# A change to a kernel

A Trainium2 kernel in raw Bass. Each change is traced through the code before it is run; then its result is given, and at the end why.

## The inputs

From the reference program:

~~~python
kernel_name = 'mk_recurrent_d2_jaxref_r8_859c8b'
~~~

The reference program's inputs, by name, type and shape:

~~~text
L0_attn_x: float32 [2, 1024, 256]
L0_attn_Wqk: float32 [256, 256]
L0_attn_bqk: float32 [256]
L0_attn_Wv: float32 [256, 256]
L0_attn_bv: float32 [256]
L0_attn_Wu: float32 [256, 256]
L0_attn_bu: float32 [256]
L0_attn_Wo: float32 [256, 256]
L0_attn_bo: float32 [256]
L0_attn_ln_g: float32 [256]
L0_attn_ln_b: float32 [256]
L0_ffn_norm_w: float32 [256]
L0_ffn_gate_w: float32 [32, 256]
L0_ffn_w13: float32 [32, 256, 256]
L0_ffn_w2: float32 [32, 128, 256]
L0_ffn_shared_gate_w: float32 [256, 128]
L0_ffn_shared_up_w: float32 [256, 128]
L0_ffn_shared_down_w: float32 [128, 256]
L1_attn_W_xproj: float32 [160, 256]
L1_attn_W_dt: float32 [256, 128]
L1_attn_b_dt: float32 [256]
L1_attn_A_log: float32 [256, 16]
L1_attn_D_param: float32 [256]
L1_ffn_sw1: float32 [341, 256]
L1_ffn_sw2: float32 [256, 341]
L1_ffn_sw3: float32 [341, 256]
L1_ffn_ew1: float32 [8, 341, 256]
L1_ffn_ew2: float32 [8, 256, 341]
L1_ffn_ew3: float32 [8, 341, 256]
L1_ffn_wr: float32 [8, 256]
~~~

## The kernel

This version passes the check below. Parts that the changes do not touch are left out, as marked.

~~~python
from contextlib import ExitStack
import concourse.bass as bass
from concourse import mybir
F32 = mybir.dt.float32
BF16 = mybir.dt.bfloat16
I32 = mybir.dt.int32
U32 = mybir.dt.uint32
ALU = mybir.AluOpType
ACT = mybir.ActivationFunctionType
AX_X = mybir.AxisListType.X
P = 128
D = 256
KD = D // P
BATCH, SEQ = 2, 1024
TOK = BATCH * SEQ
NT = TOK // P
HEAD = 16
E0, K0 = 32, 4
CAP0 = 2 * TOK * K0 // E0
I0 = 128
E1, K1 = 8, 2
H1 = D * 4 // 3
HB = -(-H1 // 3)
H1P = 3 * HB
N_STATE = 16
# ... lines 26 to 35 left out
TILES0 = NT + R0
TILES1 = NT + R1
# ... lines 38 to 43 left out
def later(t, k):
    assert isinstance(t, int) or t.min_val >= k, (t.min_val, k)
    return not isinstance(t, int) or t >= k
def pipeline(eng, n, unroll, *stages, pause=None):
    peel = 1 if min(lead for lead, _ in stages) >= 0 else 2
    def step(i, c):
        for lead, f in stages:
            if not isinstance(i, int) or 0 <= i + lead < n:
                f(i + lead, (c + lead) % unroll)
    for i in range(-max(lead for lead, _ in stages), peel * unroll):
        step(i, i)
    last = n - unroll
    cut = pause[0] // unroll if pause else peel
    for lo, hi in ((peel, cut), (cut, last // unroll)):
        if hi > lo:
            with eng.Fori(lo, hi, 1) as block:
                for c in range(unroll):
                    step(block * unroll + c, c)
        if pause and lo == peel:
            pause[1]()
    for i in range(last, n - min(lead for lead, _ in stages)):
        step(i, i)
def two_layers(nc, x, w_qvu, b_qvu, w_o, rows4, gate0, moe0, moe1, w_xproj, w_dt, per_channel, wr, out):
    rows0 = rows1 = nc.dram_tensor("rows", [TILES0 * P, D], F32, kind="Internal").ap()
    outs0 = nc.dram_tensor("outs0", [TILES0 * P, D], F32, kind="Internal").ap()
    outs1 = nc.dram_tensor("outs1", [TILES1 * P, D], F32, kind="Internal").ap()
    with ExitStack() as ctx:
        def sb(name, shape, dt=F32):
            return ctx.enter_context(nc.sbuf_tensor(name, shape, dt))
        def sem(name):
            return ctx.enter_context(nc.semaphore(name))
        class Area:
            def __init__(self, tensor, at=0):
                self.tensor, self.at = tensor, at
            def take(self, *shape, dt=F32, parts=P):
                n = 1
                for s in shape:
                    n *= s
                floats = n if dt in (F32, I32, U32) else n // 2
                v = self.tensor[0:parts, self.at:self.at + floats]
                self.at += floats
                if dt != F32:
                    v = v.bitcast(dt)
                if len(shape) == 2:
                    v = v.rearrange("p (a b) -> p a b", a=shape[0])
                if len(shape) == 3:
                    v = v.rearrange("p (a b c) -> p a b c", a=shape[0], b=shape[1])
                return v
        W = sb("W", [P, SLOTS0 * WIDTH0])
        X = sb("X", [P, NT, D])
        AR_H = sb("AR_H", [P, NT * D])
        AR_T = sb("AR_T", [P, NT * D])
        AR_U = sb("AR_U", [P, NT * D])
        R = sb("R", [P, 6144])
        H = AR_H[:, :].rearrange("p (t d) -> p t d", t=NT)
        U = AR_U[:, :].rearrange("p (t d) -> p t d", t=NT)
        XT = AR_T[:, :].rearrange("p (k n) -> p k n", k=KD)
        DELTA = AR_H[:, :].rearrange("p (k n) -> p k n", k=KD)
        DU = AR_U[:, :].rearrange("p (k n) -> p k n", k=KD)
        MB = Area(sb("MB", [P, 1024 + 512 + 2 * H1P + 2 * 3 * P + 1024]))
        ROWS = MB.take(4, D)
        ROWS_T = MB.take(2, D)
# ... lines 106 to 113 stand in the diff
        PICK = CO.take(2 * N_STATE, dt=BF16)
        IOTA_E = CO.take(E0)
        IOTA_T = CO.take(R0)
        STEPS = CO.take(NT)
        WEIGHT = CO.take(NT, K0)
        SLOT_IN = CO.take(K0, NT, dt=I32)
        SLOT_OUT = CO.take(K0, NT, dt=I32)
        W_AT = CO.take(TILES0 + 4, dt=I32)
        STAT = CO.take(4, 6)
        AGGR = CO.take(4, 2)
        MEAN_VAR = CO.take(NT, 2)
        RSTD = CO.take(NT)
        TOTAL = CO.take(NT)
        RRMS = CO.take(NT)
        A_NEG = CO.take(KD, N_STATE)
        B_DT = CO.take(KD)
        D_SKIP = CO.take(KD)
        VARS = CO.take(2, 4)
# ... lines 132 to 138 stand in the diff
        GATE0 = RA.take(KD, E0)
        B_QVU = RA.take(3 * D)
        ROW4 = RA.take(4, D)
        B_O, LN_G, LN_B, NORM_W = (ROW4[:, i, :] for i in range(4))
        TOP = RA.take(NT, 8)
        TOP_ID = RA.take(NT, 8, dt=U32)
        TOP_IDF = RA.take(NT, 8)
        XN_S = RA.take(2, D)
        H_S = RA.take(2, D)
        HT_S = RA.take(2, D)
        SMALL = RA.take(5, E0)
# ... lines 150 to 160 stand in the diff
        SMALL1 = RC.take(5, E1)
        RT1 = RC.at
        assert RC.at + 2 * NT * E1 + 2 * NT * E1 <= 6144
        RS = Area(R)
        C_SB = RS.take(2, SEQ)
        DA = RS.take(2, SEQ)
        Z = RS.take(2, SEQ)
        RD = Area(R)
        DELTA_R = RD.take(TOK)
        BC = RD.take(TOK)
        BC_HI = RD.take(TOK, dt=BF16)
        assert RD.at <= 6144
        WA = Area(W, LATE0 * WIDTH0)
# ... lines 174 to 183 left out
        RT0 = WA.at
        assert RT0 + R0 * (E0 + 1) <= SLOTS0 * WIDTH0
        WB = Area(W, SLOTS1 * WIDTH1)
        XN1 = WB.take(NT, D)
        W_DT = WB.take(D)
        W_XP = WB.take(KD, RANK + 96)
        WR = WB.take(KD, E1)
        BC3 = WB.take(TOK, dt=BF16)
        assert WB.at <= SLOTS0 * WIDTH0
        PS = ctx.enter_context(nc.psum_tensor("PS", [P, 8, 512], F32))
        MIX_BANKS = ({"rows": (0, 5), "up": (1, 2), "hid": 3, "outs": (4, 6)},
                     {"rows": (0, 0), "up": (1, 1), "hid": 3, "outs": (4, 4)})
# ... lines 196 to 199 left out
        consts_ready, consts_cleared = sem("consts_ready"), sem("consts_cleared")
        rows_copied, h_stored = sem("rows_copied"), sem("h_stored")
        v_step = sem("v_step")
        h_ready, turned0, evac0, logits0 = sem("h_ready"), sem("turned0"), sem("evac0"), sem("logits0")
        st_a, st_b, st_c, xn_s_done = sem("st_a"), sem("st_b"), sem("st_c"), sem("xn_s_done")
        class Routing:
            def __init__(self, n):
# ... lines 207 to 209 left out
                self.slots, self.experts = sem(f"slots{n}"), sem(f"experts{n}")
                self.scattered = sem(f"scattered{n}")
        r0, r1 = Routing(0), Routing(1)
# ... lines 213 to 218 left out
        class Mixture:
            def __init__(self, n):
                self.loaded = [sem(f"m{n}_loaded{i}") for i in range(2)]
                self.stored = [sem(f"m{n}_stored{i}") for i in range(2)]
                self.turned = sem(f"m{n}_turned")
                self.rows_t = sem(f"m{n}_rows_t")
                self.hidden = sem(f"m{n}_hidden")
                self.tanh = sem(f"m{n}_tanh")
# ... lines 227 to 229 left out
                self.hid_t = sem(f"m{n}_hid_t")
                self.down = sem(f"m{n}_down")
                self.outs = sem(f"m{n}_outs")
        m0, m1 = Mixture(0), Mixture(1)
        class Combine:
# ... lines 235 to 245 stand in the diff
                    self.logits = sem("c0_logits")
                else:
                    self.y_staged = sem("c1_y_staged")
                    self.y_rows = sem("c1_y_rows")
        c0, c1 = Combine(0), Combine(1)
        w1_loaded, small1_loaded, xn1_stored, out_stored = sem("w1_loaded"), sem("small1_loaded"), sem("xn1_stored"), sem("out_stored")
        xz_ready, dr_ready, bc_copied, bc_step, bc3_ready = sem("xz_ready"), sem("dr_ready"), sem("bc_copied"), sem("bc_step"), sem("bc3_ready")
# ... lines 253 to 257 left out
        def tiles_of(dram, t, n):
            return dram[bass.ds(t * P, n * P), :].rearrange("(j p) d -> p j d", p=P)
        @block.sync
        def _(sp):
            sp.dma_start(X[:, :, :], x).then_inc(x_loaded, 16)
# ... lines 263 to 275 left out
            def run_mixture(m, rows, outs, tiles, first_ready, routed_ready):
                def load(t, c):
                    if later(t, 4):
                        sp.wait_ge(m.turned, t - 2)
                    sp.dma_start(ROWS[:, c:c + 2, :], tiles_of(rows, t, 2)).then_inc(m.loaded[c // 2], 16)
                def store(t, c):
                    sp.wait_ge(m.outs, t + 2)
                    sp.dma_start(tiles_of(outs, t, 2), OUTS[:, c:c + 2, :]).then_inc(m.stored[c // 2], 16)
# ... lines 284 to 300 left out
            def combine(c, outs, between):
                for i in range(0, 2):
                    sp.dma_start(GOT[:, i, 0, :], outs[i * P:(i + 1) * P, :]).then_inc(c.shared[i], 16)
                between(0)
                with sp.Fori(1, NT // 2, 1) as b:
                    for i in range(2):
                        sp.wait_ge(c.acc, 2 * b + (i - 1))
                        sp.dma_start(GOT[:, i, 0, :], outs[bass.ds((2 * b + i) * P, P), :]).then_inc(c.shared[i], 16)
                    between(b)
            def load_w1(slot):
                at = bass.ds(slot * WIDTH1, WIDTH1)
                sp.dma_start(W[:, at], moe1[:, at]).then_inc(w1_loaded, 16)
            def first0():
                sp.wait_ge(h_stored, 16)
            def routed0():
                sp.wait_ge(zero_filled, 16 * R0 // 4)
                sp.wait_ge(r0.scattered, 16 * NT * K0)
                sp.wait_ge(h_stored, 16)
            run_mixture(m0, rows0, outs0, TILES0, first0, routed0)
            sp.wait_ge(m0.down, TILES0)
            sp.dma_start(W_DT, w_dt).then_inc(small1_loaded, 16)
            sp.dma_start(W_XP, w_xproj).then_inc(small1_loaded, 16)
            sp.dma_start(WR, wr).then_inc(small1_loaded, 16)
# ... lines 324 to 326 left out
            for i in range(2):
                sp.wait_ge(m0.stored[i], 4 * TILES0)
            combine(c0, outs0, load_w1)
            for slot in range(NT // 2, SLOTS1):
                load_w1(slot)
            sp.wait_ge(c0.xn, NT)
            sp.dma_start(tiles_of(rows1, 0, NT), XN1).then_inc(xn1_stored, 16)
            def first1():
                sp.wait_ge(xn1_stored, 16)
            def routed1():
                sp.wait_ge(r1.scattered, 16 * NT * K1)
            run_mixture(m1, rows1, outs1, TILES1, first1, routed1)
            sp.wait_ge(y_added, UNITS)
            for i in range(2):
                sp.wait_ge(m1.stored[i], 4 * TILES1)
            combine(c1, outs1, lambda b: None)
            for g in range(4):
                sp.wait_ge(c1.x, 4 * g + 4)
                sp.dma_start(out[:, 4 * g:4 * g + 4, :], X[:, 4 * g:4 * g + 4, :]).then_inc(out_stored, 16)
            sp.wait_ge(out_stored, 64)
        @block.gpsimd
# ... lines 348 to 353 stand in the diff
            pool.memset(EPS_COL, EPS_LN)
            pool.memset(W_AT[0:1, :], 0)
# ... lines 356 to 361 stand in the diff
            v = BLOCKS.rearrange("p (b j) -> p b j", j=HEAD)
            pool.affine_select(out=v, in_=v, compare_op=ALU.is_ge, fill=0.0, base=0,
                               pattern=[[-HEAD, P // HEAD], [0, HEAD]], channel_multiplier=1).then_inc(consts_cleared, 1)
            pool.wait_ge(consts_cleared, 2)
            for q in range(3):
                w = PICK[32 * q:32 * q + 32, :]
                pool.affine_select(out=w, in_=w, compare_op=ALU.not_equal, fill=1.0, base=0,
                                   pattern=[[-1, 2 * N_STATE]], channel_multiplier=1).then_inc(consts_cleared, 1)
                pool.wait_ge(consts_cleared, 3 + q)
            pool.affine_select(out=v, in_=v, compare_op=ALU.is_ge, fill=0.0, base=HEAD - 1,
                               pattern=[[HEAD, P // HEAD], [0, HEAD]], channel_multiplier=-1)
            pool.iota(IOTA_E, pattern=[[1, E0]], base=0, channel_multiplier=0, allow_small_or_imprecise_dtypes=True)
            pool.iota(IOTA_T, pattern=[[1, R0]], base=0, channel_multiplier=0, allow_small_or_imprecise_dtypes=True)
            pool.iota(STEPS, pattern=[[P, NT]], base=0, channel_multiplier=0,
                      allow_small_or_imprecise_dtypes=True).then_inc(consts_ready, 1)
            def keep_h(t, c):
                pool.wait_ge(h_ready, t + 1)
                pool.wait_ge(consts_ready, 1)
                pool.tensor_copy(H[:, bass.ds(t, 1), :], H_S[:, c:c + 1, :]).then_inc(rows_copied, 1)
            pipeline(pool, NT, 2, (0, keep_h))
            def scatter(src, rows, choices, tiles, done):
                for t in range(NT):
                    for k in range(choices):
                        pool.indirect_dma_start(
                            out=rows, out_offset=bass.IndirectOffsetOnAxis(ap=SLOT_IN[:, k, t:t + 1], axis=0),
                            in_=src[:, t, :], in_offset=None,
                            bounds_check=tiles * P - 1, oob_is_err=False).then_inc(done, 16)
            pool.wait_ge(r0.slots, 1)
            pool.wait_ge(zero_filled, 16 * R0 // 4)
# ... lines 391 to 404 stand in the diff
            pool.wait_ge(r1.slots, 1)
            pool.wait_ge(c0.xn, NT)
            scatter(XN1, rows1, K1, TILES1, r1.scattered)
            def times_c(u, c):
                pool.wait_ge(scanned, u + 1)
                pool.wait_ge(c_copied, u + 2 - c % 2)
                pool.tensor_tensor(Z[:, c % 2, :], Z[:, c % 2, :], C_SB[:, c // 2, :], ALU.mult).then_inc(hc_ready, 1)
            pipeline(pool, UNITS, 4, (0, times_c))
            pool.wait_ge(y_added, UNITS)
            for i in range(2):
                pool.wait_ge(m1.stored[i], 4 * TILES1)
            gather(c1, outs1, K1)
        def mixture_outs(eng, m):
            bank = MIX_BANKS[m is m1]
            def copy_outs(t, c):
                eng.wait_ge(m.down, t + 1)
                if later(t, 4):
                    eng.wait_ge(m.stored[c // 2], 4 * t - 4 * c)
                src = PS[:, bank["outs"][c % 2], 0:D]
                copy = eng.tensor_copy(OUTS[:, c, :], src) if m is m0 else eng.copy(OUTS[:, c, :], src)
                copy.then_inc(m.outs, 1)
            return copy_outs
        def mixture_scalar(act, m, hidden, blocks, part):
            bank = MIX_BANKS[m is m1]
            def copy_rows_t(t, c):
                act.wait_ge(m.turned, t + 1)
                if later(t, 2):
                    act.wait_ge(m.hidden, t - 1)
                act.copy(ROWS_T[:, c % 2, :], PS[:, bank["rows"][c % 2], 0:D]).then_inc(m.rows_t, 1)
            def tanh(t, c):
                act.wait_ge(m.hidden, t + 1)
                if later(t, 2):
                    act.wait_ge(m.hid_turned, t - 1)
                act.activation(HID[:, c % 2, 0:hidden], PS[:, bank["up"][c % 2], 0:hidden], ACT.Tanh,
                               scale=0.5).then_inc(m.tanh, 1)
            def copy_hid_t(t, c):
                act.wait_ge(m.hid_turned, t + 1)
                if later(t, 2):
                    act.wait_ge(m.down, t - 1)
                act.copy(HID_T[0:part, c % 2, 0:blocks * P], PS[0:part, bank["hid"], 0:blocks * P]).then_inc(m.hid_t, 1)
            return copy_rows_t, tanh, copy_hid_t
        @block.scalar
        def _(act):
# ... lines 448 to 455 left out
            def softmax(r, top, choices):
                act.wait_ge(r.diff, 1)
                act.activation(WEIGHT[:, :, 0:choices], WEIGHT[:, :, 0:choices], ACT.Exp).then_inc(r.exps, 1)
            softmax(r0, TOP, K0)
            def stage_xt(t, c):
                if later(t, 2):
                    act.wait_ge(qvu_ready, t - 1)
                act.wait_ge(evac0, NT)
                act.copy(XT_S[:, c, :].rearrange("p (k n) -> p k n", k=KD),
                         XT[:, :, bass.ds(t * P, P)]).then_inc(xt_staged, 1)
            def tables(t, c):
                act.wait_ge(pre_ready, t + 1)
                if later(t, 2):
                    act.wait_ge(qv_ready, t - 1)
                act.activation(TH[:, c, :], PRE[:, c, D:3 * D], ACT.Tanh, scale=0.5)
                act.activation(ELU[:, c, :], ELU[:, c, :], ACT.Exp).then_inc(th_ready, 1)
            def save_qt(t, c):
# ... lines 473 to 475 left out
                act.copy(XT[:, :, bass.ds(t * P, P)],
                         PS[:, 6 + c, 0:D].rearrange("p (k n) -> p k n", k=KD)).then_inc(qt_saved, 1)
            pipeline(act, NT, 2, (2, stage_xt), (0, tables), (-1, save_qt))
            def stage_qt(t, c):
                if later(t, 2):
                    act.wait_ge(o_ready, t - 1)
                act.wait_ge(qt_saved, NT)
                act.copy(QT_S[:, c, :].rearrange("p (k n) -> p k n", k=KD),
                         XT[:, :, bass.ds(t * P, P)]).then_inc(qt_staged, 1)
            def copy_zt(t, c):
                act.wait_ge(z_turned, t + 1)
                if later(t, 2):
# ... lines 488 to 491 left out
                act.activation(STAT[:, 2 + c, 2:3], STAT[:, 2 + c, 1:2], ACT.Sqrt, bias=EPS_COL).then_inc(o_dev, 1)
            pipeline(act, NT, 2, (2, stage_qt), (1, deviation), (0, copy_zt))
            rows_t, tanh, hid_t = mixture_scalar(act, m0, I0, 1, P)
            pipeline(act, TILES0, UNROLL, (2, rows_t), (1, tanh), (0, hid_t))
            def tanh_acc(cm, t, i):
# ... lines 497 to 503 stand in the diff
                    act.wait_ge(c0.logits, t - 1)
# ... lines 505 to 511 stand in the diff
            for j in range(4):
                act.wait_ge(xz_ready, j + 1)
                act.wait_ge(r1.slots, 1)
                act.copy(DELTA_R[:, 512 * j:512 * j + 512], PS[:, j % 2, :])
                act.copy(BC[0:96, 512 * j:512 * j + 512], PS[0:96, 2 + j % 2, :]).then_inc(dr_ready, 1)
            for k in range(KD):
                for j in range(4):
                    n = 4 * k + j
                    act.wait_ge(dl_max, n + 1)
                    part = DU[:, k, 512 * j:512 * j + 512]
                    act.activation(part, PS[:, 4 + n % 4, :], ACT.Abs, bias=B_DT[:, k:k + 1]).then_inc(act_step, 1)
                    act.wait_ge(act_step, n + 1)
                    act.activation(part, part, ACT.Exp, scale=-1.0).then_inc(dl_exp, 1)
# ... lines 525 to 527 left out
            def copy_c(u, c):
                act.wait_ge(c_spread, u + 1)
                if later(u, 4):
# ... lines 531 to 533 left out
            def decay(u, c):
                act.wait_ge(a_ready, 1)
                act.wait_ge(du_ready, 1)
                if later(u, 2):
                    act.wait_ge(scanned, u - 1)
                n = (u - c) // 4
                act.activation(DA[:, c % 2, :], DELTA[:, c % 2, (c // 2) * SEQ:(c // 2 + 1) * SEQ], ACT.Exp,
                               scale=A_NEG[:, c % 2, bass.ds(n, 1)]).then_inc(da_ready, 1)
            rows_t, tanh, hid_t = mixture_scalar(act, m1, H1P, 3, HB)
            copy_outs = mixture_outs(act, m1)
            pipeline(act, TILES1, UNROLL, (2, rows_t), (1, decay), (1, tanh), (0, hid_t), (2, copy_c), (-1, copy_outs))
            for u in range(TILES1, UNITS):
                copy_c(u, u % 4)
                decay(u, u % 4)
            def stage_y(t, i):
                if later(t, 2):
                    act.wait_ge(c1.y_rows, t - 1)
# ... lines 551 to 557 stand in the diff
                dve.wait_ge(m.tanh, t + 1)
                hid = HID[:, c % 2, 0:scale_cols]
                dve.scalar_tensor_tensor(out=hid, in0=hid, scalar=1.0, in1=PS[:, bank["up"][c % 2], 0:scale_cols],
                                         op0=ALU.add, op1=ALU.mult).then_inc(m.half, 1)
                dve.wait_ge(m.half, t + 1)
                dve.tensor_tensor(hid, hid, up(c), ALU.mult).then_inc(m.gated, 1)
            return gate
        @block.vector
        def _(dve):
            steps = [0]
            def link(ins):
                steps[0] += 1
                ins.then_inc(v_step, 1)
# ... lines 571 to 573 left out
            def chain(sem, start):
                n = [0]
                def then(ins):
                    n[0] += 1
                    ins.then_inc(sem, 1)
                    dve.wait_ge(consts_ready, 1)
                    dve.wait_ge(sem, start + n[0])
                return then, n
            def rsqrt(then, y, v, tmp):
                then(dve.tensor_scalar(y.bitcast(I32), v.bitcast(I32), 1, None, ALU.logical_shift_right))
                then(dve.tensor_scalar(y.bitcast(I32), y.bitcast(I32), -1.0, float(0x5f3759df), ALU.mult, ALU.add))
                for _ in range(3):
                    then(dve.tensor_tensor(tmp, y, y, ALU.mult))
                    then(dve.tensor_tensor(tmp, tmp, v, ALU.mult))
                    then(dve.tensor_scalar(tmp, tmp, -0.5, 1.5, ALU.mult, ALU.add))
                    then(dve.tensor_tensor(y, y, tmp, ALU.mult))
            def move(out, src):
                return dve.tensor_scalar(out, src, 1.0, None, ALU.mult)
            NORM_STEPS = 19
            def norms(g, c):
                four = bass.ds(4 * g, 4)
                then, n = chain(st_c, NORM_STEPS * g)
                for j in range(4):
                    dve.bn_stats(STAT[:, j, :], X[:, 4 * g + j, :]).then_inc(st_a, 1)
                dve.wait_ge(consts_ready, 1)
# ... lines 599 to 612 left out
                for j in range(4):
# ... lines 614 to 617 left out
                    dve.tensor_scalar(XN_S[:, j % 2, :], X[:, t, :], MEAN_VAR[:, t, 0:1], RSTD[:, bass.ds(t, 1)],
                                      ALU.subtract, ALU.mult).then_inc(xn_s_done, 1)
                    dve.wait_ge(xn_s_done, t + 1)
                    dve.scalar_tensor_tensor(out=H_S[:, j % 2, :], in0=XN_S[:, j % 2, :], scalar=RRMS[:, bass.ds(t, 1)],
                                             in1=NORM_W, op0=ALU.mult, op1=ALU.mult).then_inc(h_ready, 1)
            for g in range(NT // 4):
                norms(g, 0)
            def routing(r, logits, logits_ready, experts, choices, cap, routed, top, top_id, top_idf, small, area,
                        rank, count, width):
                dve.wait_ge(logits_ready, NT)
                def pick(t):
                    dve.max(top[:, t, :], logits[:, t * experts:(t + 1) * experts]).then_inc(r.top, 1)
                    dve.wait_ge(r.top, t + 1)
                    dve.max_index(top_id[:, t, :], top[:, t, :],
                                  logits[:, t * experts:(t + 1) * experts]).then_inc(r.top_id, 1)
# ... lines 633 to 641 left out
                dve.tensor_tensor(w, top[:, :, 0:choices], top[:, :, 0:1].broadcast_to([P, NT, choices]),
                                  ALU.subtract).then_inc(r.diff, 1)
# ... lines 644 to 655 left out
                else:
                    dve.tensor_tensor(mask3, chosen[:, 0, :, :], chosen[:, 1, :, :], ALU.add).then_inc(r.mask, 1)
# ... lines 658 to 664 left out
                counts, tiles, ends, start, ones = (small[:, i, :] for i in range(5))
# ... lines 666 to 700 left out
                dve.tensor_tensor(past, IOTA_T[0:1, 0:routed, None].broadcast_to([1, routed, experts]),
                                  ends[0:1, None, :].broadcast_to([1, routed, experts]), ALU.is_ge).then_inc(r.slots, 1)
                dve.wait_ge(r.slots, 1)
# ... lines 704 to 706 left out
                dve.tensor_scalar(W_AT[0:1, 1 + NT:1 + NT + routed], which, float(width), None, ALU.mult).then_inc(r.experts, 1)
            dve.wait_ge(consts_ready, 1)
# ... lines 709 to 711 left out
            dve.wait_ge(r0.experts, 1)
# ... lines 713 to 721 left out
            def make_qvu(t, c):
# ... lines 723 to 725 left out
                dve.scalar_tensor_tensor(out=Q_S[:, c, :], in0=PRE[:, c, 0:D], scalar=0.0, in1=ELU[:, c, :],
                                         op0=ALU.max, op1=ALU.add).then_inc(elu_step, 1)
# ... lines 728 to 732 left out
                dve.tensor_scalar(Q_S[:, c, :], Q_S[:, c, :], -1.0, None, ALU.add).then_inc(qv_ready, 1)
                if isinstance(t, int) and t % (NT // BATCH) == NT // BATCH - 1:
                    keep_heads(t // (NT // BATCH))
            def keep_heads(b):
                dve.wait_ge(kv_added, (b + 1) * NT // BATCH)
                for k in range(KD):
                    last = dve.tensor_tensor(KV[:, b * KD + k, :], PS[:, 4 + k, 0:P], BLOCKS, ALU.mult)
                last.then_inc(kv_ready, 1)
            half = NT // BATCH
            for b in range(BATCH):
                pipeline(dve, half, 2, (1, lambda t, c: bias_qvu(t + b * half, c)),
                         (0, lambda t, c: make_qvu(t + b * half, c)))
            def stats_o(t, c):
                dve.wait_ge(o_ready, t + 1)
                if later(t, 2):
                    dve.wait_ge(z_step, 4 * t - 4)
                dve.bn_stats(STAT[:, c, :], PS[:, c, 0:D]).then_inc(o_sums, 1)
                dve.wait_ge(consts_ready, 1)
                dve.wait_ge(o_sums, t + 1)
                dve.bn_aggr(STAT[:, 2 + c, 0:2], STAT[:, c, :]).then_inc(o_stats, 1)
            def normed(t, c):
                dve.wait_ge(o_dev, t + 1)
                if later(t, 2):
# ... lines 756 to 760 left out
                then(dve.tensor_scalar(z, o, STAT[:, 2 + c, 0:1], STAT[:, 2 + c, 2:3], ALU.subtract, ALU.mult))
                then(dve.tensor_tensor(z, z, LN_G, ALU.mult))
                then(dve.tensor_tensor(z, z, LN_B, ALU.add))
                dve.scalar_tensor_tensor(out=z, in0=z, scalar=0.5, in1=U[:, t, :], op0=ALU.mult, op1=ALU.mult)\
                    .then_inc(z_ready, 1)
            def make_s(t, c):
                dve.wait_ge(wo_done, t + 1)
                dve.wait_ge(z_ready, t + 1)
                dve.tensor_tensor(U[:, t, :], PS[:, 4 + c, 0:D], B_O, ALU.add).then_inc(s_ready, 1)
            pipeline(dve, NT, 2, (1, stats_o), (0, normed), (-1, make_s))
            dve.wait_ge(zero_filled, 16 * R0 // 4)
# ... lines 772 to 805 stand in the diff
                dve.wait_ge(sg_done, t + 1)
                dve.scalar_tensor_tensor(out=X[:, t, :], in0=TANH[:, i, :], scalar=0.5, in1=X[:, t, :],
                                         op0=ALU.mult, op1=ALU.add).then_inc(cm.x, 1)
            xn1_made, n1, n1_sums = sem("xn1_made"), sem("n1"), sem("n1_sums")
            GROUP_STEPS = 1 + 1 + 14 + 1
            def norm1(t, i):
# ... lines 812 to 815 left out
                dve.wait_ge(consts_ready, 1)
                dve.wait_ge(c0.x, t + 1)
                for j in range(4):
                    last = dve.bn_stats(STAT[:, j, :], X[:, first + j, :])
                last.then_inc(n1_sums, 4)
                dve.wait_ge(consts_ready, 1)
# ... lines 822 to 824 left out
                then(last)
                move(MEAN_VAR[:, bass.ds(first, 4), :], AGGR)
                then(dve.tensor_scalar(VARS[:, 0, :], AGGR[:, :, 1], EPS_LN, None, ALU.add))
                rsqrt(then, ROOTS[:, 0, :], VARS[:, 0, :], PRODS[:, 0, :])
                then(move(RSTD[:, bass.ds(first, 4)], ROOTS[:, 0, :]))
# ... lines 830 to 842 stand in the diff
            dve.wait_ge(a_exp, 1)
            dve.tensor_scalar(A_NEG, A_NEG, -1.0, None, ALU.mult).then_inc(a_ready, 1)
            routing(r1, PS[:, 7, :], c0.logits, E1, K1, TOK, R1, TOP1, TOP1_ID, TOP1_IDF, SMALL1, (R, RT1),
                    PS[:, 6, 0:NT * E1], PS[:, 5, 0:E1], WIDTH1)
            for q in range(3):
# ... lines 848 to 851 left out
                ins = dve.tensor_copy(part, BC_HI[32 * q:32 * q + 32, :])
                if q < 2:
                    link(dve.tensor_tensor(BC[0:96, :], BC[0:96, :], BC_HI[0:96, :], ALU.subtract))
                else:
                    ins.then_inc(bc3_ready, 1)
            for k in range(KD):
                for j in range(4):
                    n = 4 * k + j
                    dve.wait_ge(dl_psum, n + 1)
                    dve.tensor_scalar(DELTA[:, k, 512 * j:512 * j + 512], PS[:, 4 + n % 4, :], B_DT[:, k:k + 1], 0.0,
                                      ALU.add, ALU.max).then_inc(dl_max, 1)
            for k in range(KD):
                dve.wait_ge(dl_exp, 4 * (k + 1))
                dve.tensor_scalar(DU[:, k, :], DU[:, k, :], 1.0, None, ALU.add).then_inc(dl_step, 1)
            for k in range(KD):
                dve.wait_ge(dl_ln, k + 1)
                link(dve.tensor_tensor(DELTA[:, k, :], DELTA[:, k, :], DU[:, k, :], ALU.add))
                link(dve.tensor_tensor(DU[:, k, :], DELTA[:, k, :], XT[:, k, :], ALU.mult))
                ins = dve.tensor_scalar(XT[:, k, :], XT[:, k, :], D_SKIP[:, k:k + 1], None, ALU.mult)
            ins.then_inc(du_ready, 1)
            dve.wait_ge(du_ready, 1)
            def input_b(u, c):
                dve.wait_ge(b_spread, u + 2 - c % 2)
                if later(u, 2):
                    dve.wait_ge(y_added, u - 1)
                lo = (c // 2) * SEQ
                dve.tensor_tensor(Z[:, c % 2, :].rearrange("p (a b) -> p a b", a=2),
                                  DU[:, c % 2, lo:lo + SEQ].rearrange("p (a b) -> p a b", a=2),
                                  PS[:, B_BANK:B_BANK + 2, :], ALU.mult).then_inc(bu_ready, 1)
            def scan(u, c):
                dve.wait_ge(da_ready, u + 1)
                dve.wait_ge(bu_ready, u + 1)
                dve.tensor_tensor_scan(Z[:, c % 2, :], DA[:, c % 2, :], Z[:, c % 2, :], 0.0,
                                       ALU.mult, ALU.add).then_inc(scanned, 1)
            def add_y(u, c):
                dve.wait_ge(hc_ready, u + 1)
                if later(u, 2):
                    dve.wait_ge(y_added, u - 2)
                y = XT[:, c % 2, (c // 2) * SEQ:(c // 2 + 1) * SEQ]
                dve.tensor_tensor(y, y, Z[:, c % 2, :], ALU.add).then_inc(y_added, 1)
            gate = mixture_vector(dve, m1, lambda c: PS[:, 2, 0:H1P], H1P)
            pipeline(dve, TILES1, UNROLL, (-2, add_y), (0, input_b), (0, scan), (1, gate))
            for u in range(TILES1, UNITS + 2):
                if u - 2 >= TILES1:
                    add_y(u - 2, (u - 2) % 4)
                if u < UNITS:
                    input_b(u, u % 4)
                    scan(u, u % 4)
            gated1, sg1_done = sem("gated1"), sem("sg1_done")
# ... lines 901 to 908 stand in the diff
            def turn(t, c):
                pe.wait_ge(m.loaded[c // 2], 4 * t - 4 * c + 16)
                if later(t, two):
                    pe.wait_ge(m.rows_t, t + 1 - two)
                for k in range(KD):
                    last = pe.transpose(PS[:, bank["rows"][c % 2], k * P:(k + 1) * P], ROWS[:, c, k * P:(k + 1) * P], IDENT)
                last.then_inc(m.turned, 1)
            slots = SLOTS0 if m is m0 else SLOTS1
            at = {}
            def load(first, n):
                return nc.values_load_multi_w_load_instructions(
                    W_AT[0:1, bass.ds(first + 1, n)], engines=[mybir.EngineType.PE], min_val=0,
                    max_val=(slots - 1) * width, skip_runtime_bounds_check_because="VectorE keeps the table in range")[1]
            def table(t, c):
                if not isinstance(t, int) and c == 0:
                    at.clear()
                    for j, value in enumerate(load(t - 1, UNROLL + 2)):
                        at[j - 1] = value
            def offset(t, step):
                if not isinstance(t, int):
                    return at[step]
                if t not in at:
                    n = min(UNROLL, (TILES0 if m is m0 else TILES1) - t)
                    for j, value in enumerate(load(t, n)):
                        at[t + j] = value
                return at[t]
            def up(t, c):
                e = offset(t, c or UNROLL)
                pe.wait_ge(m.rows_t, t + 1)
                if m is m0:
                    if later(t, 2):
                        pe.wait_ge(m.gated, t - 1)
                    for k in range(KD):
                        last = pe.matmul(PS[:, 1 + c % 2, 0:2 * hidden], ROWS_T[:, c % 2, k * P:(k + 1) * P],
                                         W[:, bass.ds(e + 2 * k * hidden, 2 * hidden)], start=(k == 0), stop=(k == KD - 1))
                else:
                    if later(t, 1):
# ... lines 946 to 951 left out
                last.then_inc(m.hidden, 1)
# ... lines 953 to 959 left out
            def down(t, c):
                e = offset(t, -1 if c == UNROLL - 1 else c)
                pe.wait_ge(m.hid_t, t + 1)
                if later(t, two):
                    pe.wait_ge(m.outs, t + 1 - two)
# ... lines 965 to 968 left out
                last.then_inc(m.down, 1)
            return table, turn, up, turn_hidden, down
        @block.tensor
        def _(pe):
            pe.wait_ge(consts_ready, 1)
# ... lines 974 to 1018 left out
            def add_kv(t, c):
# ... lines 1020 to 1022 left out
                if isinstance(t, int) and t == 0:
                    pe.wait_ge(r0.slots, 1)
# ... lines 1025 to 1034 left out
            for b in range(BATCH):
                pipeline(pe, half, 2, (1, lambda t, c: qvu(t + b * half, c)), (0, lambda t, c: add_kv(t + b * half, c)))
            pe.wait_ge(kv_ready, 2)
            def out_heads(t, c):
                pe.wait_ge(qt_staged, t + 1)
                if later(t, 2):
# ... lines 1041 to 1045 left out
            def turn_z(t, c):
                pe.wait_ge(z_ready, t + 1)
                if later(t, 2):
                    pe.wait_ge(zt_ready, t - 1)
                for k in range(KD):
                    last = pe.transpose(PS[:, 2 + c, k * P:(k + 1) * P], Z_S[:, c, k * P:(k + 1) * P], IDENT)
                last.then_inc(z_turned, 1)
            def out_proj(t, c):
                pe.wait_ge(zt_ready, t + 1)
                if later(t, 2):
# ... lines 1056 to 1060 left out
            pipeline(pe, NT, 2, (1, out_heads), (0, turn_z), (0, out_proj))
            pe.wait_ge(w0_loaded, 16)
            pe.wait_ge(s_ready, NT)
            pe.wait_ge(r0.experts, 1)
            table, turn, up, turn_hidden, down = mixture_tensor(pe, m0, I0, 1, P, WIDTH0, 2)
            def all_experts():
                pe.wait_ge(w0_late, 16)
            pipeline(pe, TILES0, UNROLL, (0, table), (2, turn), (1, up), (0, turn_hidden), (-1, down),
# ... lines 1069 to 1088 stand in the diff
                    pe.wait_ge(dr_ready, j - 1)
                for lo, hi, bank in ((0, RANK, j % 2), (RANK, RANK + 96, 2 + j % 2)):
                    for k in range(KD):
                        last = pe.matmul(PS[0:hi - lo, bank, :], W_XP[:, k, lo:hi], XT[:, k, 512 * j:512 * j + 512],
                                         start=(k == 0), stop=(k == KD - 1))
                last.then_inc(xz_ready, 1)
            pe.wait_ge(r1.slots, 1)
# ... lines 1096 to 1109 left out
            pe.wait_ge(r1.experts, 1)
            def spread(row, part, bank):
                return pe.matmul(PS[:, bank, :], PICK[0:96, bass.ds(row, 1)].broadcast_to([96, P]),
                                 BC3[0:96, part:part + 512], start=True, stop=True)
            def spread_b(u, c):
                if c % 2:
                    return
                if later(u, 2):
# ... lines 1118 to 1121 left out
            def spread_c(u, c):
                if later(u, 1):
                    pe.wait_ge(c_copied, u)
                spread((u - c) // 4 + N_STATE, c * 512, C_BANK).then_inc(c_spread, 1)
            table, turn, up, turn_hidden, down = mixture_tensor(pe, m1, H1P, 3, HB, WIDTH1, 1)
            pipeline(pe, TILES1, UNROLL, (0, table), (2, turn), (1, up), (1, spread_b), (0, turn_hidden), (2, spread_c),
                     (-1, down))
            for u in range(TILES1, UNITS):
                spread_b(u, u % 4)
                spread_c(u, u % 4)
            pe.wait_ge(m1.outs, TILES1)
            def turn_y(t, c):
                pe.wait_ge(c1.y_staged, t + 1)
                if later(t, 2):
                    pe.wait_ge(c1.x, t - 1)
# ... lines 1137 to 1143 stand in the diff
    from concourse.bass_utils import run_bass_kernel_spmd
    g = {k: np.asarray(v) for k, v in inputs.items()}
    def blocks(w):
        return w.reshape(-1, P, w.shape[1]).transpose(1, 0, 2)
    def expert0(w13, w2):
        return np.concatenate([blocks(w13).reshape(P, -1), blocks(w2).reshape(P, -1)], axis=1)
    def expert1(w1, w3, w2):
# ... lines 1151 to 1157 left out
        return np.concatenate([z.reshape(P, -1), e.reshape(P, -1)], axis=1)
    shared0 = expert0(np.concatenate([g["L0_ffn_shared_gate_w"], g["L0_ffn_shared_up_w"]], axis=1),
                      g["L0_ffn_shared_down_w"])
    moe0 = np.concatenate([shared0] + [expert0(g["L0_ffn_w13"][e], g["L0_ffn_w2"][e]) for e in range(E0)], axis=1)
    shared1 = expert1(g["L1_ffn_sw1"], g["L1_ffn_sw3"], g["L1_ffn_sw2"])
    moe1 = np.concatenate([shared1] + [expert1(g["L1_ffn_ew1"][e], g["L1_ffn_ew3"][e], g["L1_ffn_ew2"][e])
                                       for e in range(E1)], axis=1)
# ... lines 1165 to 1168 left out
    arrays = {
        "x": g["L0_attn_x"].reshape(NT, P, D).transpose(1, 0, 2),
        "w_qvu": blocks(np.concatenate([g["L0_attn_Wqk"], g["L0_attn_Wv"], g["L0_attn_Wu"]], axis=1)),
# ... lines 1172 to 1177 left out
        "w_xproj": blocks(np.concatenate([xp[:, :RANK], bc, bc, bc], axis=1)),
        "w_dt": g["L1_attn_W_dt"].T,
        "per_channel": np.concatenate([halves(g["L1_attn_b_dt"]), halves(g["L1_attn_D_param"]),
                                       halves(g["L1_attn_A_log"])], axis=1),
# ... lines 1182 to 1190 left out
~~~

## The check

Each version is built for the chip and then run in the instruction-level simulator with its race detector on. The run must end, and the outputs must be finite and agree with the reference within bounds. A version can fail by a data race, a semaphore race, a deadlock, NaN or inf, wrong values, a read of memory that it has not written, or a refusal by the build. The simulator fills memory that was never written with NaN and refuses most reads of bytes that still belong to an earlier tile. The race detector takes semaphore waits and drains, with what follows from them, as order. Queue order serves between TensorE's matmuls and transposes, except in the row-tile case below; on another engine it does not order a compute instruction's write after an earlier compute instruction's read, whatever the distance. It also counts as data races, when nothing orders them, two engines on one PSUM bank and 32-partition quadrant, reads included; two matmuls from different row tiles of one tiling mode into one bank and quadrant; and two Pool instructions in which different Q7 cores both read or both write the same 16 partitions, the cores being counted from each operand's start partition. A wait on an engine's compute instruction covers its earlier compute instructions. Most reads of SBUF or PSUM bytes last written under another tensor's name are refused, padding included.

## Change 1, to the kernel above

~~~diff
--- before.py
+++ after.py
@@ -106,8 +106,13 @@
         HID = MB.take(2, H1P)
         HID_T = MB.take(2, 3 * P)
         OUTS = MB.take(4, D)
-        CO = Area(sb("CO", [P, 1138]))
+        MC = Area(MB.tensor)
+        DIAG = MC.take(2, K0 * P)
+        BASE = MC.take(2, D)
+        XN1_S = MC.take(4, D)
+        CO = Area(sb("CO", [P, 1138 + P]))
         IDENT = CO.take(P)
+        HALF = CO.take(P)
         BLOCKS = CO.take(P)
         BELOW = CO.take(P, dt=BF16)
         ONES = CO.take(P, dt=BF16)
@@ -132,7 +137,7 @@
         ROOTS = CO.take(2, 4)
         PRODS = CO.take(2, 4)
         EPS_COL = CO.take(1)
-        assert CO.at <= 1138
+        assert CO.at <= 1138 + P
         RA = Area(R)
         W_QVU = RA.take(KD, 3 * D)
         W_O = RA.take(KD, D)
@@ -150,11 +155,8 @@
         assert RA.at <= 6144
         RC = Area(R)
         GOT = RC.take(2, K0 + 1, D)
-        ACC = RC.take(2, D)
         TANH = RC.take(2, D)
-        XN1_S = RC.take(2, D)
         XT1_S = RC.take(2, D)
-        ST1 = RC.take(6)
         TOP1 = RC.take(NT, 8)
         TOP1_ID = RC.take(NT, 8, dt=U32)
         TOP1_IDF = RC.take(NT, 8)
@@ -235,11 +237,12 @@
             def __init__(self, n):
                 self.got = [sem(f"c{n}_got{i}") for i in range(2)]
                 self.shared = [sem(f"c{n}_shared{i}") for i in range(2)]
-                self.step = sem(f"c{n}_step")
+                self.diag = sem(f"c{n}_diag")
                 self.acc = sem(f"c{n}_acc")
                 self.tanh = sem(f"c{n}_tanh")
                 self.x = sem(f"c{n}_x")
                 if n == 0:
+                    self.base = sem("c0_base")
                     self.xn = sem("c0_xn")
                     self.turned = sem("c0_turned")
                     self.xt = sem("c0_xt")
@@ -348,6 +351,7 @@
         def _(pool):
             pool.memset(OUTS, 0.0).then_inc(zero_ready, 1)
             pool.memset(IDENT, 0.0)
+            pool.memset(HALF, 0.0)
             pool.memset(BLOCKS, 0.5)
             pool.memset(BELOW, 0.0)
             pool.memset(ONES, 1.0)
@@ -356,6 +360,8 @@
             pool.memset(PICK, 0.0).then_inc(consts_cleared, 1)
             pool.wait_ge(consts_cleared, 1)
             pool.affine_select(out=IDENT, in_=IDENT, compare_op=ALU.not_equal, fill=1.0, base=0,
+                               pattern=[[-1, P]], channel_multiplier=1)
+            pool.affine_select(out=HALF, in_=HALF, compare_op=ALU.not_equal, fill=0.5, base=0,
                                pattern=[[-1, P]], channel_multiplier=1)
             pool.affine_select(out=BELOW, in_=BELOW, compare_op=ALU.is_ge, fill=1.0, base=0,
                                pattern=[[-1, P]], channel_multiplier=1)
@@ -391,14 +397,14 @@
             pool.wait_ge(rows_copied, NT)
             scatter(H, rows0, K0, TILES0, r0.scattered)
             def gather(c, outs, choices):
-              for t in range(NT):
-                i = t % 2
-                if t >= 2:
-                    pool.wait_ge(c.acc, t - 1)
-                for k in range(choices):
-                    pool.indirect_dma_start(
-                        out=GOT[:, i, 1 + k, :], out_offset=None, in_=outs,
-                        in_offset=bass.IndirectOffsetOnAxis(ap=SLOT_OUT[:, k, t:t + 1], axis=0)).then_inc(c.got[i], 16)
+                for t in range(NT):
+                    i = t % 2
+                    if t >= 2:
+                        pool.wait_ge(c.acc, t - 1)
+                    for k in range(choices):
+                        pool.indirect_dma_start(
+                            out=GOT[:, i, 1 + k, :], out_offset=None, in_=outs,
+                            in_offset=bass.IndirectOffsetOnAxis(ap=SLOT_OUT[:, k, t:t + 1], axis=0)).then_inc(c.got[i], 16)
             for i in range(2):
                 pool.wait_ge(m0.stored[i], 4 * TILES0)
             gather(c0, outs0, K0)
@@ -497,7 +503,16 @@
                 act.wait_ge(cm.acc, t + 1)
                 if later(t, 2):
                     act.wait_ge(cm.x, t - 1)
-                act.activation(TANH[:, i, :], ACC[:, i, :], ACT.Tanh, scale=0.5).then_inc(cm.tanh, 1)
+                act.activation(TANH[:, i, :], PS[:, 2 + i, 0:D], ACT.Tanh, scale=0.5).then_inc(cm.tanh, 1)
+            def diagonals(cm, m, t, i, choices, tiles):
+                act.wait_ge(consts_ready, 1)
+                if later(t, 2):
+                    act.wait_ge(cm.acc, t - 1)
+                else:
+                    act.wait_ge(m.turned, tiles)
+                for k in range(choices):
+                    last = act.activation(DIAG[:, i, k * P:(k + 1) * P], IDENT, ACT.Copy, scale=WEIGHT[:, t, k:k + 1])
+                last.then_inc(cm.diag, 1)
             def save_xt1(t, i):
                 act.wait_ge(c0.turned, t + 1)
                 if later(t, 2):
@@ -505,7 +520,8 @@
                 act.copy(XT1_S[:, i, :], PS[:, i, 0:D])
                 act.copy(XT[:, :, bass.ds(t * P, P)],
                          PS[:, i, 0:D].rearrange("p (k n) -> p k n", k=KD)).then_inc(c0.xt, 1)
-            pipeline(act, NT, 4, (0, lambda t, c: tanh_acc(c0, t, c % 2)), (-4, lambda t, c: save_xt1(t, c % 2)))
+            pipeline(act, NT, 4, (1, lambda t, c: diagonals(c0, m0, t, c % 2, K0, TILES0)),
+                     (0, lambda t, c: tanh_acc(c0, t, c % 2)), (-4, lambda t, c: save_xt1(t, c % 2)))
             act.wait_ge(small1_loaded, 96)
             act.activation(A_NEG, A_NEG, ACT.Exp).then_inc(a_exp, 1)
             softmax(r1, TOP1, K1)
@@ -551,7 +567,8 @@
                 act.wait_ge(y_added, UNITS)
                 act.copy(XT1_S[:, i, :].rearrange("p (k n) -> p k n", k=KD),
                          XT[:, :, bass.ds(t * P, P)]).then_inc(c1.y_staged, 1)
-            pipeline(act, NT, 2, (1, stage_y), (0, lambda t, i: tanh_acc(c1, t, i)))
+            pipeline(act, NT, 2, (1, lambda t, i: diagonals(c1, m1, t, i, K1, TILES1)), (1, stage_y),
+                     (0, lambda t, i: tanh_acc(c1, t, i)))
         def mixture_vector(dve, m, up, scale_cols):
             bank = MIX_BANKS[m is m1]
             def gate(t, c):
@@ -772,34 +789,18 @@
             gate = mixture_vector(dve, m0, lambda c: PS[:, 1 + c % 2, I0:2 * I0], I0)
             copy_outs = mixture_outs(dve, m0)
             pipeline(dve, TILES0, UNROLL, (1, gate), (-1, copy_outs))
-            def sum_rows(cm, t, i, choices, base):
-                if later(t, 2):
-                    dve.wait_ge(cm.x, t - 1)
-                dve.wait_ge(cm.shared[i], 8 * t - 8 * i + 16)
-                base(t, i)
-                for k in range(choices):
-                    if k == 0:
-                        dve.wait_ge(cm.got[i], 8 * choices * (t - i) + 16 * choices)
-                    dve.wait_ge(cm.step, choices * t + 1 + k)
-                    ins = dve.scalar_tensor_tensor(out=ACC[:, i, :], in0=GOT[:, i, 1 + k, :],
-                                                   scalar=WEIGHT[:, t, k:k + 1], in1=ACC[:, i, :],
-                                                   op0=ALU.mult, op1=ALU.add)
-                    if k < choices - 1:
-                        ins.then_inc(cm.step, 1)
-                ins.then_inc(cm.acc, 1)
-            xn_again = sem("xn_again")
-            def base0(t, i):
-                dve.tensor_scalar(ACC[:, i, :], X[:, t, :], MEAN_VAR[:, t, 0:1], RSTD[:, bass.ds(t, 1)],
-                                  ALU.subtract, ALU.mult).then_inc(xn_again, 1)
-                dve.wait_ge(xn_again, t + 1)
-                dve.scalar_tensor_tensor(out=ACC[:, i, :], in0=GOT[:, i, 0, :], scalar=0.5, in1=ACC[:, i, :],
-                                         op0=ALU.mult, op1=ALU.add).then_inc(c0.step, 1)
-            def base1(t, i):
-                dve.tensor_scalar(ACC[:, i, :], GOT[:, i, 0, :], 0.5, None, ALU.mult).then_inc(c1.step, 1)
+            def base0(t, c):
+                if later(t, 2):
+                    dve.wait_ge(c0.acc, t - 1)
+                else:
+                    dve.wait_ge(m0.turned, TILES0)
+                    dve.wait_ge(m0.hidden, TILES0)
+                dve.tensor_scalar(BASE[:, c % 2, :], X[:, t, :], MEAN_VAR[:, t, 0:1], RSTD[:, bass.ds(t, 1)],
+                                  ALU.subtract, ALU.mult).then_inc(c0.base, 1)
             gated, sg_done = sem("gated"), sem("sg_done")
             def new_x(cm, t, i, s, gated, sg_done):
                 dve.wait_ge(cm.tanh, t + 1)
-                dve.scalar_tensor_tensor(out=TANH[:, i, :], in0=TANH[:, i, :], scalar=1.0, in1=ACC[:, i, :],
+                dve.scalar_tensor_tensor(out=TANH[:, i, :], in0=TANH[:, i, :], scalar=1.0, in1=PS[:, 2 + i, 0:D],
                                          op0=ALU.add, op1=ALU.mult).then_inc(gated, 1)
                 dve.wait_ge(gated, t + 1)
                 s(t, i).then_inc(sg_done, 1)
@@ -830,13 +831,16 @@
                 assert n[0] == GROUP_STEPS
                 for j in range(4):
                     u = first + j
-                    if later(u, 2):
-                        dve.wait_ge(c0.turned, u - 1)
-                    dve.tensor_scalar(XN1_S[:, j % 2, :], X[:, u, :], MEAN_VAR[:, u, 0:1], RSTD[:, bass.ds(u, 1)],
+                    if later(u, 4):
+                        dve.wait_ge(c0.turned, u - 3)
+                    else:
+                        dve.wait_ge(m0.down, TILES0)
+                        dve.wait_ge(m0.stored[0], 4 * TILES0)
+                    dve.tensor_scalar(XN1_S[:, j, :], X[:, u, :], MEAN_VAR[:, u, 0:1], RSTD[:, bass.ds(u, 1)],
                                       ALU.subtract, ALU.mult).then_inc(xn1_made, 1)
                     dve.wait_ge(xn1_made, u + 1)
-                    move(XN1[:, u, :], XN1_S[:, j % 2, :]).then_inc(c0.xn, 1)
-            pipeline(dve, NT, 4, (1, lambda t, c: sum_rows(c0, t, c % 2, K0, base0)),
+                    move(XN1[:, u, :], XN1_S[:, j, :]).then_inc(c0.xn, 1)
+            pipeline(dve, NT, 4, (1, base0),
                      (0, lambda t, c: new_x(c0, t, c % 2, lambda t, i: dve.tensor_tensor(
                          TANH[:, i, :], TANH[:, i, :], U[:, t, :], ALU.mult), gated, sg_done)),
                      (0, norm1))
@@ -901,8 +905,7 @@
             def s1(t, i):
                 dve.wait_ge(c1.y_rows, t + 1)
                 return dve.tensor_tensor(TANH[:, i, :], TANH[:, i, :], PS[:, i, 0:D], ALU.mult)
-            pipeline(dve, NT, 2, (1, lambda t, i: sum_rows(c1, t, i, K1, base1)),
-                     (0, lambda t, i: new_x(c1, t, i, s1, gated1, sg1_done)))
+            pipeline(dve, NT, 2, (0, lambda t, i: new_x(c1, t, i, s1, gated1, sg1_done)))
         def mixture_tensor(pe, m, hidden, blocks, part, width, banks):
             bank = MIX_BANKS[m is m1]
             two = 2 if m is m0 else 1
@@ -1069,20 +1072,35 @@
                      pause=(NT - UNROLL, all_experts))
             pe.wait_ge(small1_loaded, 96)
             pe.wait_ge(m0.outs, TILES0)
+            def sum_rows(cm, t, i, choices):
+                pe.wait_ge(cm.diag, t + 1)
+                pe.wait_ge(cm.shared[i], 8 * t - 8 * i + 16)
+                pe.wait_ge(cm.got[i], 8 * choices * (t - i) + 16 * choices)
+                if later(t, 2):
+                    pe.wait_ge(cm.x, t - 1)
+                terms = [(HALF, GOT[:, i, 0, :])]
+                if cm is c0:
+                    pe.wait_ge(c0.base, t + 1)
+                    terms.append((IDENT, BASE[:, i, :]))
+                for k in range(choices):
+                    terms.append((DIAG[:, i, k * P:(k + 1) * P], GOT[:, i, 1 + k, :]))
+                for n, (weights, rows) in enumerate(terms):
+                    last = pe.matmul(PS[:, 2 + i, 0:D], weights, rows, start=(n == 0), stop=(n == len(terms) - 1))
+                last.then_inc(cm.acc, 1)
             def turn1(t, c):
                 pe.wait_ge(c0.xn, t + 1)
                 if later(t, 2):
                     pe.wait_ge(c0.xt, t - 1)
                 for k in range(KD):
-                    last = pe.transpose(PS[:, c, k * P:(k + 1) * P], XN1_S[:, c, k * P:(k + 1) * P], IDENT)
+                    last = pe.transpose(PS[:, c % 2, k * P:(k + 1) * P], XN1_S[:, c, k * P:(k + 1) * P], IDENT)
                 last.then_inc(c0.turned, 1)
             def logits1(t, c):
                 pe.wait_ge(c0.xt, t + 1)
                 for k in range(KD):
-                    last = pe.matmul(PS[:, 7, bass.ds(t * E1, E1)], XT1_S[:, c, k * P:(k + 1) * P], WR[:, k, :],
+                    last = pe.matmul(PS[:, 7, bass.ds(t * E1, E1)], XT1_S[:, c % 2, k * P:(k + 1) * P], WR[:, k, :],
                                      start=(k == 0), stop=(k == KD - 1))
                 last.then_inc(c0.logits, 1)
-            pipeline(pe, NT, 2, (0, turn1), (-1, logits1))
+            pipeline(pe, NT, 4, (0, lambda t, c: sum_rows(c0, t, c % 2, K0)), (-4, turn1), (-5, logits1))
             ranks(r1, (R, RT1), E1, K1, PS[:, 6, 0:NT * E1], PS[:, 5, 0:E1])
             for j in range(4):
                 if j >= 2:
@@ -1137,7 +1155,7 @@
                 for k in range(KD):
                     last = pe.transpose(PS[:, c, k * P:(k + 1) * P], XT1_S[:, c, k * P:(k + 1) * P], IDENT)
                 last.then_inc(c1.y_rows, 1)
-            pipeline(pe, NT, 2, (0, turn_y))
+            pipeline(pe, NT, 2, (1, turn_y), (0, lambda t, i: sum_rows(c1, t, i, K1)))
 def kernel(**inputs):
     import numpy as np
     import concourse.bacc as bacc
~~~

### Trace

1. The diff in order.
- Views: `MC` over `MB.tensor` gives `DIAG`, `BASE`, `XN1_S`; `CO` grows by P floats for `HALF`.
- `RC` loses `ACC` (512), `XN1_S` (512) and `ST1` (6).
- Semaphores: `step` becomes `diag`; `c0.base` is new.
- Pool: `HALF` memset and affine_select, a reindented `gather`.
- ACT: `tanh_acc` reads PSUM bank 2+i; `diagonals` writes `DIAG`.
- DVE: `sum_rows` and `base1` go, `base0` writes `BASE`, `new_x` reads bank 2+i, `norm1` uses four `XN1_S` slots.
- PE: `sum_rows` as matmuls into banks 2 and 3, `turn1`/`logits1` at leads -4/-5, and c1's `turn_y` at lead 1.

2. Aliases in `MB`. HB = 114 and H1P = 342. `ROWS` is 0..1024, `ROWS_T` 1024..1536, `HID` 1536..2220, `HID_T` 2220..2988, `OUTS` 2988..4012. `DIAG` is 0..1024, `BASE` 1024..1536, `XN1_S` 1536..2560. The tensor name is the same. Does each first write follow the last reader? `DIAG` at t<2 waits `m.turned, tiles`, the last transposes of `ROWS`, which themselves waited for the loads. `BASE` waits `m0.hidden, TILES0`, the last readers of `ROWS_T`. `XN1_S` at u<4 waits `m0.down, TILES0`, which covers PE's reads of `HID` and `HID_T`.

3. Return of those bytes to m1. `first1` waits `xn1_stored`, issued after `c0.xn` reaches 16, hence after every `c0.x`, `tanh` and `c0.acc`. `HID` is rewritten after `m1.hidden`, a PE increment behind all `turn1` on that queue. Ordered.

4. c0 hand run. PE step 4 is `sum_rows(4)` (x>=3, diag>=5, base>=5) and `turn1(0)` (xn>=1). DVE makes base0(4) at step 3, new_x(3), and then the group-0 `XN1_S`. At DVE step 7, u=7 waits `c0.turned` >= 4, that is turn1(3) at PE step 7, behind sum_rows(7), which needs x>=6 from new_x(5). ACT save_xt1(0) at step 4 needs turned 1; PE issues that after sum_rows(4), and tanh(4) needs acc 5 from the same step. turn1(3) needs xt>=2, from ACT step 5. Middle: u=11 waits turned 8, turn1(7) at PE step 11, needing xt 6 from ACT step 9, which needs logits 4 from PE step 9. Tail: turn1(12..15) run at steps 16..19 and logits1(15) at 20. No cycle appears.

5. Slots. `turn1`'s c is (c-4)%4, so XN1_S slot t%4 matches `norm1`'s j; the rewrite waits `turned, u-3`. `XT1_S` and banks 0/1 use c%2, t's parity.

6. Banks 2 and 3. Before c0, PE waits `m0.outs, TILES0`, a DVE increment after all `gate` reads; bank 3's ACT read is behind `hid_t` and then `down`. Within c0, `sum_rows` t waits `cm.x, t-1`, and x follows both ACT's tanh read and DVE's read of the bank. The ACT and DVE reads of one bank are ordered by `cm.tanh`. Before xz writes banks 2/3, PE's turn1(15) waited xn 16, after all x. `new_x` has one PSUM input, which the Trainium skill allows.

7. c1. PE step -1 is turn_y(0); step 0 is turn_y(1) and sum_rows(0); turn_y(2) at step 1 waits x 1, available from sum_rows(0). diagonals(2) waits acc 1. `GOT` is loaded after `y_added`. These waits advance.

8. Removed waits. The old DVE waits on `got`, `shared` and `x` reappear in PE's `sum_rows`; `c.acc` still releases `GOT`. `HALF` is covered by `consts_ready`, waited at PE's start.

9. The shift inside `R`. Old offsets: GOT 2560, ACC 3072, TANH 3584, XN1_S 4096, XT1_S 4608, ST1 4614, three TOP arrays of 128 to 4998, SMALL1 40 to 5038 = old RT1. New: GOT 2560, TANH 3072, XT1_S 3584, TOP1 3712, TOP1_ID 3840, TOP1_IDF 3968, SMALL1 4008 = new RT1. Everything from `TOP1` on moved down 1030 floats. Which later tenant of `R` now meets the routing scratch? `DELTA_R` is 0..2048, `BC` 2048..4096, `BC_HI` 4096..5120. Formerly RT1 = 5038 lay clear of `BC`; of these three, only DVE's own BC_HI overlapped it. Now `BC` covers TOP1, SMALL1 and RT1's first 88 floats.

10. Who writes `BC`? ACT: `act.wait_ge(xz_ready, j + 1)`, `act.wait_ge(r1.slots, 1)`, `act.copy(BC[0:96, 512 * j:...])`. At j=3 this writes floats 3584..4096 on partitions 0..95.

11. Who still uses RT1 after `r1.slots`? The increment is on the instruction producing `past` itself: `dve.tensor_tensor(past, ... ALU.is_ge).then_inc(r.slots, 1)`. DVE then waits for it, runs lines left out, and reads `which` in `dve.tensor_scalar(W_AT..., which, ...).then_inc(r.experts, 1)`. So `past` must be read, and `which` written and read, after `r1.slots`. Their placement is in left-out lines, but `routing` receives `(R, RT1)`, and `assert RT0 + R0 * (E0 + 1)` is exactly past (R0*E0) plus which (R0) from the area's start. With either first, partition 0 at 4008..4096 holds part of them.

12. Does another wait close it? ACT's j=3 needs `xz_ready` 4; PE's j=3 needs `dr_ready` 2, from ACT j=1, which needs only `r1.slots`. PE's `r1.experts` wait comes after the xz loop. ACT waits on no DVE event later than `r1.slots` before this copy. No path orders DVE's use of `past`/`which` before ACT's write, so a detector that follows waits sees a conflict whatever the timing.

13. The other newly covered parts: `TOP1` and its index arrays feed the slots before `r1.slots`; `XT1_S` is read by PE before xz on its own queue; `TANH` readers precede `r1.slots`.

14. Weighing: the aliases, banks and pipeline close. The remaining fault is ACT's fourth `BC` copy against DVE's expert-table step in `R`, unordered on every schedule. A data race is forecast; the reservation is that the scratch layout is inferred from the asserts. Wrong expert offsets would be the secondary effect.

Verdict before the run: it fails with a data race (chance of passing: 20 in 100).

### Result

The version failed with a data race.

~~~text
RaceCondition: Single-core race (core 0)
WRITE(R) without proper synchronization with prior op READ(R) which is DVE instruction #1050, but this WRITE is only synchronized with DVE instructions through #1049.
Prior Instruction I-4041 : DVE TensorReduce wait:S[slots1]>=1 out=[dt.float32@R_set+4328:[[6144, 1], [1, 40]]] in=[dt.float32@R_set+4008:[[6144, 1], [8, 40], [1, 8]]] op=AluOpType.add axis=AxisListType.X  update:S[v_step]++1
Current Instruction I-1775 : ACT TensorCopy out=[dt.float32@R_set+3584:[[6144, 96], [1, 512]]] in=[dt.float32@PS_set+1536:[[4096, 96], [1, 512]]]  update:S[dr_ready]++1
~~~

## Trying a fix

Steps 9 to 12 found this. ACT I-1775 writes `BC` floats 3584 to 4095 in `R`; DVE #1050, TensorReduce I-4041, reads `past` from 4008, after `slots1`. Waiting for `r1.experts` orders every ACT copy after that read and the later read of `which`.

~~~diff
--- before.py
+++ after.py
@@ -528,5 +528,5 @@
             for j in range(4):
                 act.wait_ge(xz_ready, j + 1)
-                act.wait_ge(r1.slots, 1)
+                act.wait_ge(r1.experts, 1)
                 act.copy(DELTA_R[:, 512 * j:512 * j + 512], PS[:, j % 2, :])
                 act.copy(BC[0:96, 512 * j:512 * j + 512], PS[0:96, 2 + j % 2, :]).then_inc(dr_ready, 1)
~~~

`r1.experts` is on the DVE instruction that reads `which`, so it covers the reduce too. `BC_HI` now also overlies `which` at 4328; DVE's copies there likely follow `dr_ready`, which inherits the new order. PE's xz loop feeds nothing DVE needs before `r1.experts`, so no cycle appears in the printed lines. Space is unchanged. The risk is a left-out line or a later hidden fault in c1's new matmul sum; passing remains likely. Chance of passing: 84 in 100.

The patched version passed the check.

The pass confirms that no wait cycle arises and that no second fault shows in c1's matmul sum. All four copies now wait for `r1.experts`, though only the fourth meets the scratch; the old wait also stood before all four, so the cure is hardly wider. That DVE's writes to `BC_HI` follow `dr_ready` rested on left-out lines; the pass shows no race there. It settles nothing about the chip.

## Why change 1 failed

By the check's rule, a wait on an engine's compute instruction covers its earlier compute instructions and none after it. `r1.slots` is raised by the writer of `past`, so it never covered the readers. Before the change only position protected them: `RT1` was 5038 and `BC` ended at 4096. The Trainium skill's overview calls unsynced access by independent engines a real hazard. An ACT write landing first would corrupt the expert table; that timing was not run on a chip.

The trace in hindsight. Steps 9 to 12 decided it; their offsets recount correctly, and the message bears them out.

One false detail is in step 4: "logits 4 from PE step 9". With lead -5, `logits1(3)` raises the count to 4 at PE step 8; step 9 gives 5. The absence of a cycle there does not depend on it.

Step 11 inferred the scratch layout from an assert because the consuming lines were left out. The message settles that doubt: the reduce reads 4008..4328 and writes 4328..4368 directly after it.

Step 13 passed over `SMALL1`, also newly under `BC`, and wrongly counted `TANH` as newly covered: it lay under `BC` before the change too, at 3072..3584, and lies there now at 2560..3072. The patched version passed with both as they are.

To carry over. When buffers are removed from a region that several sequential views carve up, recompute every later offset against the other views. For each new overlap, check that the wait covers the last reader of the bytes, not only the instruction that wrote them.
